# A change to a kernel

A Trainium2 kernel in raw Bass. Each change is traced through the code before it is run; then its result is given, and at the end why.

## The inputs

From the reference program:

~~~python
kernel_name = 'mk_vit_tower_d1_tok_img1024_r4_315dd4'
~~~

The reference program's inputs, by name, type and shape:

~~~text
x: float32 [32, 64, 64, 3]
L0_tok_weight: float32 [256, 768]
L0_attn_Wq: float32 [256, 1024]
L0_attn_Wk: float32 [256, 1024]
L0_attn_Wv: float32 [256, 1024]
L0_attn_Wo: float32 [1024, 256]
L0_attn_bo: float32 [256]
L0_ffn_gate_w: float32 [256, 8]
L0_ffn_gate_b: float32 [8]
L0_ffn_w1: float32 [8, 256, 512]
L0_ffn_b1: float32 [8, 512]
L0_ffn_w2: float32 [8, 256, 512]
L0_ffn_b2: float32 [8, 512]
L0_ffn_wg: float32 [8, 512, 512]
L0_ffn_bg: float32 [8, 512]
L0_ffn_w3: float32 [8, 512, 256]
L0_ffn_b3: float32 [8, 256]
~~~

## The kernel

This version passes the check below. Parts that the changes do not touch are left out, as marked.

~~~python
import concourse.bass as bass
from concourse import mybir
from contextlib import ExitStack
def vit_block_kernel(
    nc: bass.Bass,
    patches: bass.AP,
    tok_w: bass.AP,
    wq: bass.AP,
    wk: bass.AP,
    wv: bass.AP,
    wo: bass.AP,
    bo: bass.AP,
    gate_w: bass.AP,
    gate_b: bass.AP,
    expert_w: bass.AP,
    b3: bass.AP,
    slot_rows: bass.AP,
    out: bass.AP,
    ffn: int,
):
    f32 = mybir.dt.float32
    f32r = mybir.dt.float32r
# ... lines 23 to 25 left out
    ALU = mybir.AluOpType
    ACT = mybir.ActivationFunctionType
    AX = mybir.AxisListType
    P = 128
    TT, _, DC, _ = patches.shape
    TOK = TT * P
    H = tok_w.shape[1]
    HC = H // P
    INNER = wq.shape[1]
    DH = 64
    HEADS = INNER // DH
    IC = INNER // P
    SEQ = 16
    QUAD = 32
    NQ = P // QUAD
    E = gate_w.shape[1]
    TOPK = 2
    FC = ffn // P
    F = ffn
    EW = expert_w.shape[2]
    O_W1, O_W2, O_WG = 0, HC * F, 2 * HC * F
    O_B1 = O_WG + FC * F
    O_B2 = O_B1 + FC
    O_W3 = O_B2 + FC
    O_BG = O_W3 + FC * H
    OVER = (TOK * TOPK - 1) // P
    BLOCKS = E + OVER
    ITERS = BLOCKS + 1
    EXTRA = ITERS + 2 - E
    SCALE = 1.0 / ((1.0 / H ** 0.5) * (DC * P) ** 0.5)
    EPS = 1e-5
    BETA = 1.0 / DH ** 0.5
    MASKED = -3.0e38
    CONSTS = 21
    ctx = ExitStack()
    with ctx:
        def sb(name, shape, dt=f32):
            return ctx.enter_context(nc.sbuf_tensor(name, shape, dt))
        def sem(name):
            return ctx.enter_context(nc.semaphore(name))
        early = sb("early", [P, DC * (TOK + H)])
        x_sb = early[:, 0:DC * TOK].rearrange("p (t c n) -> p t c n", t=TT, c=DC)
        tw_sb = early[:, DC * TOK:DC * (TOK + H)].rearrange("p (c h) -> p c h", c=DC)
        x2s = early[:, 0:F].rearrange("p (c n) -> p c n", c=FC)
        zT, sT = (early[:, a * F:(a + 2) * F].rearrange("p (b c n) -> p b c n", b=2, c=FC) for a in (1, 3))
        o_tok = early[:, 0:2 * INNER].rearrange("p (a n) -> p a n", a=2)
        ysb = early[:, 5 * F:5 * F + 2 * H].rearrange("p (a h) -> p a h", a=2)
        wv_parts = sb("wv_parts", [P, 2, HC, INNER], f32r)
        wo_sb = sb("wo_sb", [P, IC, H])
        qT = sb("qT", [P, IC, TOK])
        kT = sb("kT", [P, IC, TOK])
        v_sb = sb("v_sb", [P, TT, INNER])
        oT = sb("oT", [P, IC, TOK])
        ysel = qT[:, 0:TOPK * TT * H // TOK, :].rearrange("p a n -> p (a n)").rearrange("p (k t h) -> p k t h", k=TOPK, t=TT)
        bo_sb = sb("bo_sb", [P, H])
        gw_sb = sb("gw_sb", [P, HC, E])
        gb_sb = sb("gb_sb", [P, E])
        b3_sb = sb("b3_sb", [P, 2, H])
        hbuf = sb("hbuf", [P, TT, H])
        nrm = sb("nrm", [P, TT, H])
        stats = sb("stats", [P, TT, 6])
        mv = sb("mv", [P, TT, 2])
        vare = sb("vare", [P, TT])
        halved = sb("halved", [P, TT])
        newton = sb("newton", [P, TT, 8])
        rough = sb("rough", [P, TT], i32)
        rstd = sb("rstd", [P, TT])
        nT = sb("nT", [P, HC, TOK])
        mask = sb("mask", [P, QUAD])
        sc = sb("sc", [P, TT, HEADS, QUAD])
# ... lines 96 to 129 left out
        gdiff = sb("gdiff", [P, TT])
        gth = sb("gth", [P, TT])
        prob = sb("prob", [P, TOPK, TT])
        rank = sb("rank", [P, TT, E])
        rank_b = sb("rank_b", [P, 2, TT])
        nrm_parts = sb("nrm_parts", [P, 2, TT, H], f32r)
        rel = sb("rel", [P, TOPK, TT])
        onehot = sb("onehot", [P, TT, 2 * P], f32r)
        table_in = sb("table_in", [P, 1])
        eps_c = sb("eps_c", [P, 1])
        zrow = sb("zrow", [P, H])
        xT = sb("xT", [P, HC, 2 * P])
        wv_raw = qT[:, 0:HC * INNER // TOK].rearrange("p a n -> p (a n)").rearrange("p (c n) -> p c n", c=HC)
        wq_raw, wk_raw = (oT[:, a * HC * INNER // TOK:(a + 1) * HC * INNER // TOK].rearrange("p a n -> p (a n)").rearrange("p (c n) -> p c n", c=HC)
                          for a in range(2))
        with nc.sbuf_tensor("wq_parts", [P, 2, HC, INNER], f32r) as wq_parts, \
                nc.sbuf_tensor("wk_parts", [P, 2, HC, INNER], f32r) as wk_parts, \
                nc.sbuf_tensor("nT_parts", [P, 2, HC, TOK], f32r) as nT_parts:
            pass
        ew = sb("ew", [P, 2, EW])
        psA = ctx.enter_context(nc.psum_tensor("psA", [P, 2, 512], f32))
        psB = ctx.enter_context(nc.psum_tensor("psB", [P, 2, 512], f32))
        psC = ctx.enter_context(nc.psum_tensor("psC", [P, 4, 512], f32))
        p_x1, p_x2, p_gat, p_g, p_y = psA[:, 0, :], psA[:, 1, :], psB[:, 0, :], psB[:, 1, :], psC[:, 0, 0:H]
        x_loaded = [sem(f"x_loaded{t}") for t in range(TT)]
        tw_loaded, wv_loaded, wq_loaded, wk_loaded, wo_loaded, small_loaded = (
            sem(n) for n in ("tw_loaded", "wv_loaded", "wq_loaded", "wk_loaded", "wo_loaded", "small_loaded"))
        w12_loaded, wg_loaded, w3_loaded = ([sem(f"{n}{i}") for i in range(2)] for n in ("w12_loaded", "wg_loaded", "w3_loaded"))
        const_ready = sem("const_ready")
        tok_done, h_ready, stats_done, var_ready, newton_ready, root_ready, rstd_ready, nrm_ready, nTp_done, nT_ready, nTh_ready, nTl_ready = (
            sem(n) for n in ("tok_done", "h_ready", "stats_done", "var_ready", "newton_ready", "root_ready", "rstd_ready", "nrm_ready", "nTp_done", "nT_ready", "nTh_ready", "nTl_ready"))
        v_done, v_evac, q_done, q_evac, k_done, k_evac = (
            sem(n) for n in ("v_done", "v_evac", "q_done", "q_evac", "k_done", "k_evac"))
        sc_done, sc_evac, mx_ready, sub_ready, exp_ready, rs_ready, rr_ready, p_ready, pT_ready = (
            sem(n) for n in ("sc_done", "sc_evac", "mx_ready", "sub_ready", "exp_ready", "rs_ready", "rr_ready", "p_ready", "pT_ready"))
        pv_done, o_ready, oTp_done, oT_ready, wo_done, hb_ready = (
            sem(n) for n in ("pv_done", "o_ready", "oTp_done", "oT_ready", "wo_done", "hb_ready"))
        lg_done, lg_ready, m8_ready, ix_ready, pick_ready, both_ready, absent_ready, cum_done, route, table_ready, slots_ready = (
            sem(n) for n in ("lg_done", "lg_ready", "m8_ready", "ix_ready", "pick_ready", "both_ready", "absent_ready", "cum_done", "route", "table_ready", "slots_ready"))
        prob_step, gth_ready = sem("prob_step"), sem("gth_ready")
        wvh_ready, wvl_ready, wqh_ready, wql_ready, wkh_ready, wkl_ready = (
            sem(n) for n in ("wvh_ready", "wvl_ready", "wqh_ready", "wql_ready", "wkh_ready", "wkl_ready"))
        h1_ready, ixf_ready = sem("h1_ready"), sem("ixf_ready")
        rel_ready, hot_part, hot_ready, gat_done, xT_ready, up2_done, up_done, x2_ready, z_ready = (
            sem(n) for n in ("rel_ready", "hot_part", "hot_ready", "gat_done", "xT_ready", "up2_done", "up_done", "x2_ready", "z_ready"))
        g_done, s_ready, y_done, y_ready, rank_ready, nh_ready, nl_ready = (
            sem(n) for n in ("g_done", "s_ready", "y_done", "y_ready", "rank_ready", "nh_ready", "nl_ready"))
        y_stored = [sem(f"y_stored{i}") for i in range(2)]
        ysel_loaded = [sem(f"ysel_loaded{i}") for i in range(TT)]
        rows_zeroed = sem("rows_zeroed")
        rel_renewed = sem("rel_renewed")
        mix_ready, out_ready, out_stored = sem("mix_ready"), sem("out_ready"), sem("out_stored")
        block = ctx.enter_context(nc.Block())
        PARTS = ((0, 0), (1, 0), (0, 1))
        def half(weights, a):
            return weights[:, :, a * INNER // 2:(a + 1) * INNER // 2]
        def fixed(b):
            return isinstance(b, int)
        def at_least(engine, signal, count):
            if not fixed(count) or count >= 1:
                engine.wait_ge(signal, count)
        def guarded(engine, n_blocks, block_no, stage, *args):
            if fixed(block_no) and block_no < E:
                if block_no >= 0:
                    stage(block_no, *args)
            else:
                with engine.If(n_blocks > block_no):
                    stage(block_no, *args)
        @block.sync
        def _(sp):
            sp.dma_start(tw_sb[:], tok_w.rearrange("(c p) h -> p c h", p=P)).then_inc(tw_loaded, 16)
            for t in range(TT):
                sp.dma_start(x_sb[:, t], patches[t]).then_inc(x_loaded[t], 16)
            sp.dma_start(wv_raw, wv.rearrange("(c p) n -> p c n", p=P)).then_inc(wv_loaded, 16)
            sp.dma_start(wq_raw, wq.rearrange("(c p) n -> p c n", p=P)).then_inc(wq_loaded, 16)
            sp.dma_start(wk_raw, wk.rearrange("(c p) n -> p c n", p=P)).then_inc(wk_loaded, 16)
            sp.dma_start(wo_sb[:], wo.rearrange("(c p) n -> p c n", p=P)).then_inc(wo_loaded, 16)
            def expert(b):
                return b if fixed(b) else sp.value_load(etabi[0:1, bass.ds(b, 1)], min_val=0, max_val=E - 1)
            def load(e, par, lo, hi, signal):
                sp.dma_start(ew[:, par, lo:hi], expert_w[bass.ds(e, 1), :, lo:hi].rearrange("e p n -> (e p) n")
                             ).then_inc(signal[par], 16)
            def load_w12(b, par):
                load(expert(b), par, 0, O_WG, w12_loaded)
            def load_wg(b, par):
                load(expert(b), par, O_WG, O_W3, wg_loaded)
            def load_w3(b, par):
                e = expert(b)
                load(e, par, O_W3, EW, w3_loaded)
                sp.dma_start(b3_sb[:, par], b3[bass.ds(e, 1), :].rearrange("e h -> (e h)").partition_broadcast(P)
                             ).then_inc(w3_loaded[par], 16)
            sp.wait_ge(q_done, IC)
            sp.wait_ge(k_done, IC)
            sp.wait_ge(v_done, TT)
            for b in range(2):
                load_w12(b, b)
                load_wg(b, b)
                load_w3(b, b)
            def next_w12(b, par):
                sp.wait_ge(up_done, b - 1)
                load_w12(b, par)
            def next_wg(b, par):
                sp.wait_ge(g_done, b - 1)
                load_wg(b, par)
            def next_w3(b, par):
                sp.wait_ge(y_ready, b - 1)
                load_w3(b, par)
            def store_y(b, par):
                sp.wait_ge(y_ready, b + 1)
                sp.dma_start(slot_rows[bass.ds(b * P, P), :], ysb[:, par]).then_inc(y_stored[par], 16)
            sp.wait_ge(rows_zeroed, 16)
            def turn(k, par, n_blocks=None):
                guarded(sp, n_blocks, k + 2, next_w12, par)
                if not fixed(k) or k >= 1:
                    guarded(sp, n_blocks, k + 1, next_wg, 1 - par)
                guarded(sp, n_blocks, k - 2, store_y, par)
                if not fixed(k) or k >= 2:
                    guarded(sp, n_blocks, k, next_w3, par)
            for k in range(4):
                turn(k, k % 2)
            sp.wait_ge(table_ready, 1)
            n_blocks = sp.value_load(nbi[0:1, 0:1], min_val=E, max_val=BLOCKS)
            with sp.Fori(2, ITERS // 2) as i:
                for par in range(2):
                    turn(2 * i + par, par, n_blocks)
            guarded(sp, n_blocks, BLOCKS - 1, store_y, (BLOCKS - 1) % 2)
            for t in range(TT):
                sp.wait_ge(out_ready, t + 1)
                sp.dma_start(out[t * P:(t + 1) * P, :], hbuf[:, t]).then_inc(out_stored, 16)
            sp.wait_ge(out_stored, 16 * TT)
        @block.gpsimd
        def _(pool):
            nc.gpsimd.memset(ident[:], 0.0).then_inc(const_ready, 1)
            nc.gpsimd.memset(tri[:], 1.0).then_inc(const_ready, 1)
            nc.gpsimd.memset(ones[:], 1.0).then_inc(const_ready, 1)
            nc.gpsimd.memset(mask[:], 0.0).then_inc(const_ready, 1)
            nc.gpsimd.memset(zero8[:], 0.0).then_inc(const_ready, 1)
            nc.gpsimd.iota(iotai[:], pattern=[[1, P]], base=0, channel_multiplier=0).then_inc(const_ready, 1)
            nc.gpsimd.iota(prowi[:], pattern=[[0, 1]], base=0, channel_multiplier=1).then_inc(const_ready, 1)
            nc.gpsimd.memset(eps_c[:], EPS).then_inc(const_ready, 1)
            nc.gpsimd.memset(zrow[:], 0.0).then_inc(const_ready, 1)
            pool.wait_ge(const_ready, 9)
            nc.gpsimd.affine_select(out=ident[:], in_=ident[:], compare_op=ALU.not_equal, fill=1.0, base=0,
                                    pattern=[[-1, P]], channel_multiplier=1).then_inc(const_ready, 1)
            pool.wait_ge(const_ready, 10)
            nc.gpsimd.affine_select(out=tri[:], in_=tri[:], compare_op=ALU.is_gt, fill=0.0, base=0,
                                    pattern=[[1, P]], channel_multiplier=-1).then_inc(const_ready, 1)
            for q in range(NQ):
                m = mask[q * QUAD:(q + 1) * QUAD, :]
                pool.wait_ge(const_ready, 11 + q)
                nc.gpsimd.affine_select(out=m, in_=m, compare_op=ALU.is_ge, fill=MASKED, base=0,
                                        pattern=[[-1, QUAD]], channel_multiplier=1).then_inc(const_ready, 1)
            for q in range(NQ):
                m = mask[q * QUAD:(q + 1) * QUAD, 0:SEQ]
                pool.wait_ge(const_ready, 15 + q)
                nc.gpsimd.affine_select(out=m, in_=m, compare_op=ALU.is_gt, fill=MASKED, base=SEQ,
                                        pattern=[[0, SEQ]], channel_multiplier=-1).then_inc(const_ready, 1)
            pool.wait_ge(const_ready, 19)
            nc.gpsimd.tensor_copy(iota[:], iotai[:]).then_inc(const_ready, 1)
            pool.wait_ge(const_ready, 20)
            nc.gpsimd.tensor_copy(prow[:, 0:1], prowi[:]).then_inc(const_ready, 1)
            for raw, parts, highs, signal in ((wv_raw, wv_parts, wvh_ready, wvl_ready), (wk_raw, wk_parts, wkh_ready, wkl_ready)):
                for a in range(2):
                    pool.wait_ge(highs, a + 1)
                    nc.gpsimd.tensor_tensor(half(parts[:, 1], a), half(raw, a), half(parts[:, 0], a).bitcast(f32), ALU.subtract
                                            ).then_inc(signal, 1)
            pool.wait_ge(table_ready, 1)
            n_blocks = pool.value_load(nbi[0:1, 0:1], min_val=E, max_val=BLOCKS)
            def stored(b):
                pool.wait_ge(y_stored[b % 2], 16 * (b // 2 + 1))
            for b in range(E - 2, BLOCKS):
                guarded(pool, n_blocks, b, stored)
            pool.wait_ge(slots_ready, 1)
            for t in range(TT):
                for k in range(TOPK):
                    nc.gpsimd.indirect_dma_start(
                        out=ysel[:, k, t, :], out_offset=None, in_=slot_rows,
                        in_offset=bass.IndirectOffsetOnAxis(ap=sloti[:, k, t:t + 1], axis=0),
                        bounds_check=BLOCKS * P - 1, oob_is_err=True).then_inc(ysel_loaded[t], 16)
        @block.scalar
        def _(act):
            act.dma_start(bo_sb[:], bo.partition_broadcast(P)).then_inc(small_loaded, 16)
            act.dma_start(gw_sb[:], gate_w.rearrange("(c p) e -> p c e", p=P)).then_inc(small_loaded, 16)
            act.dma_start(gb_sb[:], gate_b.partition_broadcast(P)).then_inc(small_loaded, 16)
            act.wait_ge(const_ready, CONSTS)
            act.dma_start(slot_rows[E * P:BLOCKS * P, :].rearrange("(b p) h -> p b h", p=P),
                          zrow[:].rearrange("p (a h) -> p a h", a=1).broadcast_to([P, OVER, H])).then_inc(rows_zeroed, 16)
            def transposed_out(n, bank):
                act.wait_ge(nTp_done, n + 1)
                t = n % TT
                nc.scalar.activation(nT[:, :, t * P:(t + 1) * P], bank[:, t % 2, 0:HC * P].rearrange("p (c n) -> p c n", c=HC),
                                     ACT.Copy).then_inc(nT_ready, 1)
            def weights_high(raw, parts, a, loaded, signal):
                act.wait_ge(loaded, 16)
                nc.scalar.activation(half(parts[:, 0], a), half(raw, a), ACT.Copy).then_inc(signal, 1)
            def transposed_high(t):
                act.wait_ge(nTp_done, t + 1)
                nc.scalar.activation(nT_parts[:, 0, :, t * P:(t + 1) * P], psB[:, t % 2, 0:HC * P].rearrange("p (c n) -> p c n", c=HC),
                                     ACT.Copy).then_inc(nTh_ready, 1)
            for t in range(TT):
                act.wait_ge(tok_done, t + 1)
                nc.scalar.activation(hbuf[:, t], psA[:, t % 2, 0:H], ACT.Copy, scale=SCALE).then_inc(h_ready, 1)
                act.wait_ge(var_ready, t + 1)
                nc.scalar.activation(newton[:, t, 0:1], mv[:, t, 1:2], ACT.Sqrt, bias=eps_c[:]).then_inc(root_ready, 1)
# ... lines 334 to 340 left out
            transposed_high(3)
            weights_high(wk_raw, wk_parts, 0, wk_loaded, wkh_ready)
            weights_high(wq_raw, wq_parts, 1, wq_loaded, wqh_ready)
            weights_high(wk_raw, wk_parts, 1, wk_loaded, wkh_ready)
            for c in range(IC):
                act.wait_ge(q_done, c + 1)
                nc.scalar.activation(qT[:, c], psC[:, 2 - 2 * (c % 2), :], ACT.Copy, scale=BETA).then_inc(q_evac, 1)
            nc.scalar.activation(table_in[:], eps_c[:], ACT.Exp)
            def exponentials(t):
                act.wait_ge(sub_ready, t + 1)
                nc.scalar.activation(sc[:, t], sc[:, t], ACT.Exp).then_inc(exp_ready, 1)
            def heads_out(t):
                act.wait_ge(pv_done, t + 1)
                at_least(act, oTp_done, t - 1)
                nc.scalar.activation(o_tok[:, t % 2, 0:512], psC[:, 2, :], ACT.Copy).then_inc(o_ready, 1)
            def heads_transposed(t):
                act.wait_ge(oTp_done, t + 1)
                nc.scalar.activation(oT[:, 0:4, t * P:(t + 1) * P], psB[:, 0, :].rearrange("p (c n) -> p c n", c=4), ACT.Copy
                                     ).then_inc(oT_ready, 1)
            def values_out(t, bank):
                act.wait_ge(v_done, t + 1)
                nc.scalar.activation(v_sb[:, t], psC[:, bank:bank + 2, :].rearrange("p a n -> p (a n)"), ACT.Copy
                                     ).then_inc(v_evac, 1)
            exponentials(0)
# ... lines 365 to 382 left out
            def x_out(b):
                act.wait_ge(gat_done, b // 2 + 1)
                nc.scalar.activation(xT[:].rearrange("p c n -> p (c n)"), p_gat, ACT.Copy).then_inc(xT_ready, 1)
            def x2_out(b, par):
                act.wait_ge(up2_done, b + 1)
                act.wait_ge(wg_loaded[par], 8 * (b - par) + 16)
                at_least(act, z_ready, b)
                for c in range(FC):
                    nc.scalar.activation(x2s[:, c], p_x2[:, c * P:(c + 1) * P], ACT.Identity, bias=ew[:, par, O_B2 + c:O_B2 + c + 1]
                                         ).then_inc(x2_ready, 1)
            def silu(b, par):
                act.wait_ge(g_done, b + 1)
                act.wait_ge(w3_loaded[par], 16 * (b - par) + 32)
                at_least(act, y_done, b - 1)
                for c in range(FC):
                    nc.scalar.activation(sT[:, par, c], p_g[:, c * P:(c + 1) * P], ACT.Silu, bias=ew[:, par, O_BG + c:O_BG + c + 1]
                                         ).then_inc(s_ready, 1)
            def turn(k, par, n_blocks=None):
                guarded(act, n_blocks, k, x2_out, par)
                if par == 1:
                    guarded(act, n_blocks, k + 1, x_out)
                guarded(act, n_blocks, k - 1, silu, 1 - par)
            x_out(0)
            for k in range(4):
                turn(k, k % 2)
            act.wait_ge(prob_step, 1)
            nc.scalar.activation(gth[:], gdiff[:], ACT.Tanh, scale=0.5).then_inc(gth_ready, 1)
            act.wait_ge(table_ready, 1)
            n_blocks = act.value_load(nbi[0:1, 0:1], min_val=E, max_val=BLOCKS)
            with act.Fori(2, ITERS // 2) as i:
                for par in range(2):
                    turn(2 * i + par, par, n_blocks)
        @block.vector
        def _(dve):
            def layer_norm(n, source_ready, source_count):
                t = n % TT
                dve.wait_ge(source_ready, source_count)
                nc.vector.bn_stats(stats[:, t], hbuf[:, t]).then_inc(stats_done, 1)
                dve.wait_ge(stats_done, n + 1)
                nc.vector.bn_aggr(mv[:, t], stats[:, t]).then_inc(var_ready, 1)
# ... lines 423 to 438 left out
                def step(i, instruction):
                    instruction.then_inc(newton_ready, 1)
                    dve.wait_ge(newton_ready, base + i)
# ... lines 442 to 458 left out
            def normalise(n):
                t = n % TT
                dve.wait_ge(rstd_ready, n + 1)
                nc.vector.tensor_scalar(nrm[:, t], hbuf[:, t], mv[:, t, 0:1], rstd[:, t:t + 1], ALU.subtract, ALU.mult
                                        ).then_inc(nrm_ready, 1)
            def values_out(t):
                dve.wait_ge(v_done, t + 1)
                nc.vector.tensor_copy(v_sb[:, t], psC[:, 2 * (t % 2):2 * (t % 2) + 2, :].rearrange("p a n -> p (a n)")
                                      ).then_inc(v_evac, 1)
            def transposed_low(t):
                dve.wait_ge(nTh_ready, t + 1)
                at = slice(t * P, (t + 1) * P)
                nc.vector.tensor_tensor(nT_parts[:, 1, :, at], psB[:, t % 2, 0:HC * P].rearrange("p (c n) -> p c n", c=HC),
                                        nT_parts[:, 0, :, at].bitcast(f32), ALU.subtract).then_inc(nTl_ready, 1)
            def wq_low(a):
                dve.wait_ge(wqh_ready, a + 1)
                nc.vector.tensor_tensor(half(wq_parts[:, 1], a), half(wq_raw, a), half(wq_parts[:, 0], a).bitcast(f32), ALU.subtract
                                        ).then_inc(wql_ready, 1)
# ... lines 477 to 485 left out
            values_out(0)
            dve.wait_ge(small_loaded, 48)
            for t in range(TT):
                nc.vector.tensor_tensor(hbuf[:, t], hbuf[:, t], bo_sb[:], ALU.add).then_inc(hb_ready, 1)
            dve.wait_ge(const_ready, CONSTS)
            nc.vector.tensor_scalar(sbase[:], iota[:, 0:E], float(P), None, ALU.mult).then_inc(route, 1)
            for c in range(IC):
                dve.wait_ge(k_done, c + 1)
                nc.vector.tensor_copy(kT[:, c], psC[:, 3 - 2 * (c % 2), :]).then_inc(k_evac, 1)
            def scores_out(t):
                dve.wait_ge(sc_done, 1)
                nc.vector.tensor_tensor(sc[:, t].rearrange("p (u c) k -> p u c k", u=2),
                                        (psA, psB)[t // 2][:, :, t % 2 * IC * QUAD:(t % 2 + 1) * IC * QUAD].rearrange("p u (c k) -> p u c k", c=IC),
                                        mask[:].rearrange("p (a b k) -> p a b k", a=1, b=1).broadcast_to([P, 2, IC, QUAD]),
                                        ALU.add).then_inc(sc_evac, 1)
            def shift(t):
                dve.wait_ge(sc_evac, t + 1)
                nc.vector.tensor_reduce(mx[:, t], sc[:, t], AX.X, ALU.max).then_inc(mx_ready, 1)
                dve.wait_ge(mx_ready, t + 1)
                nc.vector.tensor_tensor(sc[:, t], sc[:, t], mx[:, t].rearrange("p (h a) -> p h a", a=1).broadcast_to([P, HEADS, QUAD]),
                                        ALU.subtract).then_inc(sub_ready, 1)
            def probabilities(t):
                dve.wait_ge(exp_ready, t + 1)
                nc.vector.tensor_reduce(rs[:, t], sc[:, t], AX.X, ALU.add).then_inc(rs_ready, 1)
                dve.wait_ge(rs_ready, t + 1)
                nc.vector.reciprocal(rr[:, t], rs[:, t]).then_inc(rr_ready, 1)
                dve.wait_ge(rr_ready, t + 1)
                nc.vector.tensor_tensor(sc[:, t], sc[:, t], rr[:, t].rearrange("p (h a) -> p h a", a=1).broadcast_to([P, HEADS, QUAD]),
                                        ALU.mult).then_inc(p_ready, 1)
                dve.wait_ge(p_ready, t + 1)
                at_least(dve, pv_done, t - 1)
                nc.vector.transpose(pT[:, t % 2].rearrange("p h k -> p (h k)"), sc[:, t].rearrange("p h k -> p (h k)")
                                    ).then_inc(pT_ready, 1)
            def heads_out(t):
                dve.wait_ge(pv_done, t + 1)
                at_least(dve, oTp_done, t - 1)
                nc.vector.tensor_copy(o_tok[:, t % 2, 512:1024], psC[:, 3, :]).then_inc(o_ready, 1)
            def heads_transposed(t):
                dve.wait_ge(oTp_done, t + 1)
                nc.vector.tensor_copy(oT[:, 4:8, t * P:(t + 1) * P], psB[:, 1, :].rearrange("p (c n) -> p c n", c=4)
                                      ).then_inc(oT_ready, 1)
            def hidden_out(t):
                dve.wait_ge(wo_done, t + 1)
                if t == 0:
                    dve.wait_ge(hb_ready, TT)
                nc.vector.tensor_tensor(hbuf[:, t], psC[:, t % 2, 0:H], hbuf[:, t], ALU.add).then_inc(h1_ready, 1)
                layer_norm(TT + t, h1_ready, t + 1)
            def norm_parts(t):
                dve.wait_ge(nrm_ready, TT + t + 1)
                nc.vector.tensor_copy(nrm_parts[:, 0, t], nrm[:, t]).then_inc(nh_ready, 1)
                dve.wait_ge(nh_ready, t + 1)
                nc.vector.tensor_tensor(nrm_parts[:, 1, t], nrm[:, t], nrm_parts[:, 0, t].bitcast(f32), ALU.subtract
                                        ).then_inc(nl_ready, 1)
            scores_out(0)
            shift(0)
# ... lines 541 to 590 left out
            def step(instruction):
                chain[0] += 1
                instruction.then_inc(route, 1)
                dve.wait_ge(route, chain[0])
            cumulated = psC[:, 2, 0:TT * E].rearrange("p (t e) -> p t e", t=TT)
            def over_experts(tile):
                return tile.rearrange("p (a e) -> p a e", a=1).broadcast_to([P, TT, E])
            def of_token(slots):
                for k in range(TOPK):
                    nc.vector.tensor_tensor(pickslot[:, k], pick[:, k], slots, ALU.mult).then_inc(route, 1)
                    chain[0] += 1
                dve.wait_ge(route, chain[0])
            dve.wait_ge(cum_done, 1)
            dve.wait_ge(absent_ready, TT)
            nc.vector.tensor_tensor(rank[:], cumulated, absent[:], ALU.add).then_inc(rank_ready, 1)
            def build_onehot(b, par):
                dve.wait_ge(rank_ready, 1)
                at_least(dve, gat_done, b // 2)
                nc.vector.tensor_copy(rank_b[:, par], rank[:, :, bass.ds(b, 1)].rearrange("p t a -> p (t a)")).then_inc(rel_ready, 1)
                dve.wait_ge(rel_ready, b + 1)
                for t in range(TT):
                    nc.vector.tensor_scalar(onehot[:, t, par * P:(par + 1) * P], iota[:], rank_b[:, par, t:t + 1], None, ALU.is_equal
                                            ).then_inc(hot_ready, 1)
            def build_over_onehot(b, par):
                dve.wait_ge(rel_ready, b + 1)
                dve.wait_ge(gat_done, b // 2)
                for t in range(TT):
                    nc.vector.tensor_scalar(onehot[:, t, par * P:(par + 1) * P], iota[:], rel[:, 0, t:t + 1], None, ALU.is_equal
                                            ).then_inc(hot_part, 1)
                for t in range(TT):
                    dve.wait_ge(hot_part, TT * (b - E) + t + 1)
                    nc.vector.scalar_tensor_tensor(onehot[:, t, par * P:(par + 1) * P], iota[:], rel[:, 1, t:t + 1], onehot[:, t, par * P:(par + 1) * P].bitcast(f32),
                                                   ALU.is_equal, ALU.add).then_inc(hot_ready, 1)
                dve.wait_ge(hot_ready, TT * (b + 1))
                nc.vector.tensor_scalar(rel[:], rel[:], -float(P), None, ALU.add).then_inc(rel_ready, 1)
            def gated(b, par):
                dve.wait_ge(up_done, b + 1)
                at_least(dve, g_done, b - 1)
                for c in range(FC):
                    dve.wait_ge(x2_ready, FC * b + c + 1)
                    multiplied = nc.vector.scalar_tensor_tensor(zT[:, par, c], p_x1[:, c * P:(c + 1) * P], ew[:, par, O_B1 + c:O_B1 + c + 1],
                                                                x2s[:, c], ALU.add, ALU.mult)
                multiplied.then_inc(z_ready, 1)
            def y_out(b, par):
                dve.wait_ge(y_done, b + 1)
                dve.wait_ge(w3_loaded[par], 16 * (b - par) + 32)
                if not fixed(b) or b >= 2:
                    dve.wait_ge(y_stored[par], 8 * (b - par))
                nc.vector.tensor_tensor(ysb[:, par], p_y, b3_sb[:, par], ALU.add).then_inc(y_ready, 1)
            def pair_of(b, onehots):
                onehots(b, 0)
                onehots(b + 1, 1)
            def turn(k, par, onehots, n_blocks=None):
                guarded(dve, n_blocks, k, gated, par)
                if par == 0:
                    guarded(dve, n_blocks, k + 2, pair_of, onehots)
                guarded(dve, n_blocks, k - 2, y_out, par)
            build_onehot(0, 0)
            build_onehot(1, 1)
            step(nc.vector.tensor_copy(pos[:, TT], psC[:, 2, TT * E:(TT + 1) * E]))
            count = pos[:, TT]
            step(nc.vector.tensor_scalar(wk8[:, 0], count, float(P), None, ALU.is_gt))
            step(nc.vector.scalar_tensor_tensor(wk8[:, 1], count, float(2 * P), wk8[:, 0], ALU.is_gt, ALU.add))
            step(nc.vector.scalar_tensor_tensor(wk8[:, 2], count, float(3 * P), wk8[:, 1], ALU.is_gt, ALU.add))
            step(nc.vector.tensor_tensor_scan(cum[:], wk8[:, 2], zero8[:], 0.0, ALU.add, ALU.add))
            step(nc.vector.tensor_scalar(nbf[:], cum[:, E - 1:E], float(E), None, ALU.add))
# ... lines 657 to 664 left out
            nc.vector.tensor_copy(etabi[:], etab[:]).then_inc(table_ready, 1)
            step(nc.vector.tensor_tensor(obase[:], cum[:], wk8[:, 2], ALU.subtract))
            step(nc.vector.tensor_scalar(obase[:], obase[:], float(P), float((E - 1) * P), ALU.mult, ALU.add))
            step(nc.vector.tensor_tensor(obase[:], obase[:], sbase[:], ALU.subtract))
            step(nc.vector.tensor_scalar(over8[:], cumulated, float(P), None, ALU.is_ge))
            step(nc.vector.tensor_tensor(over8[:], over8[:], over_experts(obase[:]), ALU.mult))
# ... lines 671 to 674 left out
            nc.vector.tensor_copy(sloti[:], slotf[:]).then_inc(slots_ready, 1)
            nc.vector.tensor_tensor(gdiff[:], m8[:, :, 0], m8[:, :, 1], ALU.subtract).then_inc(prob_step, 1)
            n_blocks = dve.value_load(nbi[0:1, 0:1], min_val=E, max_val=BLOCKS)
            for k in range(4):
                turn(k, k % 2, build_onehot)
            with dve.Fori(2, E // 2 - 1) as i:
                for par in range(2):
                    turn(2 * i + par, par, build_onehot, n_blocks)
            nc.vector.tensor_scalar(rel[:], slotf[:], -float(E * P), None, ALU.add).then_inc(rel_ready, 1)
            with dve.Fori(E // 2 - 1, ITERS // 2) as i:
                for par in range(2):
                    turn(2 * i + par, par, build_over_onehot, n_blocks)
            guarded(dve, n_blocks, BLOCKS - 1, y_out, (BLOCKS - 1) % 2)
            dve.wait_ge(gth_ready, 1)
            nc.vector.tensor_scalar(prob[:, 0], gth[:], 0.5, 0.5, ALU.mult, ALU.add).then_inc(prob_step, 1)
            nc.vector.tensor_scalar(prob[:, 1], gth[:], -0.5, 0.5, ALU.mult, ALU.add).then_inc(prob_step, 1)
            dve.wait_ge(prob_step, 3)
            for t in range(TT):
                dve.wait_ge(ysel_loaded[t], 16 * TOPK)
                nc.vector.scalar_tensor_tensor(hbuf[:, t], ysel[:, 0, t], prob[:, 0, t:t + 1], hbuf[:, t], ALU.mult, ALU.add
                                               ).then_inc(mix_ready, 1)
                dve.wait_ge(mix_ready, t + 1)
                nc.vector.scalar_tensor_tensor(hbuf[:, t], ysel[:, 1, t], prob[:, 1, t:t + 1], hbuf[:, t], ALU.mult, ALU.add
                                               ).then_inc(out_ready, 1)
        @block.tensor
        def _(pe):
            mm = nc.tensor.matmul
            pe.wait_ge(tw_loaded, 16)
            for t in range(TT):
                pe.wait_ge(x_loaded[t], 16)
                if t >= 2:
                    pe.wait_ge(h_ready, t - 1)
                for c in range(DC):
                    last = mm(psA[:, t % 2, 0:H], x_sb[:, t, c], tw_sb[:, c], start=(c == 0), stop=(c == DC - 1))
                last.then_inc(tok_done, 1)
            pe.wait_ge(const_ready, CONSTS)
            def transposes(n, bank):
                t = n % TT
                pe.wait_ge(nrm_ready, n + 1)
                at_least(pe, nTl_ready if n < TT else nT_ready, t - 1)
                for c in range(HC):
                    last = nc.tensor.transpose(bank[:, t % 2, c * P:(c + 1) * P], nrm[:, t, c * P:(c + 1) * P], ident[:])
                last.then_inc(nTp_done, 1)
            def values(t, a):
                bank = 2 * (t == 1) + a
                if a == 0:
                    pe.wait_ge(nTl_ready, t + 1)
                    if t == 1:
                        pe.wait_ge(q_evac, IC - 1)
                        pe.wait_ge(k_evac, IC - 1)
                    if t == 2:
                        pe.wait_ge(q_evac, IC)
                        pe.wait_ge(k_evac, IC)
                    if t == 3:
                        pe.wait_ge(v_evac, 3)
                if t == 0:
                    pe.wait_ge(wvl_ready, a + 1)
                for n, (w, x) in enumerate(PARTS):
                    for c in range(HC):
                        last = mm(psC[:, bank, :], nT_parts[:, x, c, t * P:(t + 1) * P], half(wv_parts[:, w], a)[:, c],
                                  start=(n == 0 and c == 0), stop=(n == 2 and c == HC - 1))
                if a == 1:
                    last.then_inc(v_done, 1)
            for t in range(TT - 1):
                transposes(t, psB)
# ... lines 740 to 743 left out
            def project(c, parts, split, bank, done, evacuated):
                if c == 1:
                    pe.wait_ge(v_evac, 1)
                elif c >= 2:
                    pe.wait_ge(evacuated, c - 1)
                pe.wait_ge(split, 1 if c < IC // 2 else 2)
                for n, (w, x) in enumerate(PARTS):
                    for a in range(HC):
                        last = mm(psC[:, bank, :], parts[:, w, a, c * P:(c + 1) * P], nT_parts[:, x, a, :],
                                  start=(n == 0 and a == 0), stop=(n == 2 and a == HC - 1))
                last.then_inc(done, 1)
            def scores(c):
                pe.wait_ge(q_evac, c + 1)
# ... lines 757 to 759 left out
                for t in range(TT):
                    for j in range(NQ):
                        tok = slice(t * P + j * QUAD, t * P + (j + 1) * QUAD)
                        for u in range(2):
                            last = mm((psA, psB)[t // 2][j * QUAD:(j + 1) * QUAD, u, (t % 2 * IC + c) * QUAD:(t % 2 * IC + c + 1) * QUAD],
                                      qT[u * DH:(u + 1) * DH, c, tok], kT[u * DH:(u + 1) * DH, c, tok], start=True, stop=True)
                if c == IC - 1:
                    last.then_inc(sc_done, 1)
            for c in range(IC):
                project(c, wq_parts, wql_ready, 2 - 2 * (c % 2), q_done, q_evac)
# ... lines 770 to 772 left out
            def weigh_values(t, j):
                if j == 0:
                    pe.wait_ge(pT_ready, t + 1)
                    pe.wait_ge(v_evac, max(t, 1) + 1)
                    at_least(pe, o_ready, 2 * t)
                quad = slice(j * QUAD, (j + 1) * QUAD)
                for h in range(HEADS):
                    last = mm(psC[quad, 2 + h // IC, (h % IC) * DH:(h % IC + 1) * DH],
                              pT[quad, t % 2, (h % 2) * IC + h // 2, :], v_sb[quad, t, h * DH:(h + 1) * DH],
                              start=True, stop=True)
                if j == NQ - 1:
                    last.then_inc(pv_done, 1)
            def transpose_heads(t):
                pe.wait_ge(o_ready, 2 * t + 2)
                if t == 0:
                    pe.wait_ge(sc_evac, TT)
                at_least(pe, oT_ready, 2 * t)
                for c in range(IC):
                    last = nc.tensor.transpose(psB[:, c // 4, (c % 4) * P:(c % 4 + 1) * P], o_tok[:, t % 2, c * P:(c + 1) * P], ident[:])
                last.then_inc(oTp_done, 1)
            def project_out(t, c0, c1):
                if c0 == 0:
                    pe.wait_ge(oT_ready, 2 * t + 2)
                    if t == 0:
                        pe.wait_ge(v_evac, TT)
                        pe.wait_ge(wo_loaded, 16)
                    at_least(pe, h1_ready, t - 1)
                for c in range(c0, c1):
                    last = mm(psC[:, t % 2, 0:H], oT[:, c, t * P:(t + 1) * P], wo_sb[:, c], start=(c == 0), stop=(c == IC - 1))
                if c1 == IC:
                    last.then_inc(wo_done, 1)
            def logits(t0, t1):
                pe.wait_ge(nT_ready, t1)
                for t in range(t0, t1):
                    for c in range(HC):
                        last = mm(psC[:, 3, t * E:(t + 1) * E], nT[:, c, t * P:(t + 1) * P], gw_sb[:, c],
                                  start=(c == 0), stop=(c == HC - 1))
                last.then_inc(lg_done, 1)
            scores(IC - 1)
            values(1, 0)
# ... lines 813 to 815 left out
            for t in range(TT):
# ... lines 817 to 833 left out
                transpose_heads(t)
            pe.wait_ge(small_loaded, 48)
            logits(0, TT // 2)
            project_out(TT - 1, 0, 3)
# ... lines 838 to 841 left out
            for t in range(TT + 1):
                pe.wait_ge(both_ready, min(t + 1, TT))
                for a in range(min(t + 1, TT)):
                    last = mm(psC[:, 2, t * E:(t + 1) * E], tri[:] if a == t else ones[:], both[:, a],
                              start=(a == 0), stop=(a == min(t, TT - 1)))
            last.then_inc(cum_done, 1)
            def gather(b):
                pe.wait_ge(hot_ready, TT * (b + 2))
                if fixed(b) and b == 0:
                    pe.wait_ge(nl_ready, TT)
                at_least(pe, xT_ready, b // 2)
                for c in range(HC):
                    for part in range(2):
                        for t in range(TT):
                            last = mm(p_gat[:, c * 2 * P:(c + 1) * 2 * P], nrm_parts[:, part, t, c * P:(c + 1) * P], onehot[:, t],
                                      start=(part == 0 and t == 0), stop=(part == 1 and t == TT - 1))
                last.then_inc(gat_done, 1)
            def up(b, par):
                pe.wait_ge(xT_ready, (b - par) // 2 + 1)
                pe.wait_ge(w12_loaded[par], 8 * (b - par) + 16)
                at_least(pe, z_ready, b)
                for bank, matrix in ((p_x2, O_W2), (p_x1, O_W1)):
                    for f in range(FC):
                        for c in range(HC):
                            at = matrix + c * F + f * P
                            last = mm(bank[:, f * P:(f + 1) * P], ew[:, par, at:at + P], xT[:, c, par * P:(par + 1) * P],
                                      start=(c == 0), stop=(c == HC - 1))
                    last.then_inc(up2_done if bank is p_x2 else up_done, 1)
            def gate(b, par):
                pe.wait_ge(z_ready, b + 1)
                pe.wait_ge(wg_loaded[par], 8 * (b - par) + 16)
                at_least(pe, s_ready, FC * b)
                for g in range(FC):
                    for c in range(FC):
                        at = O_WG + c * F + g * P
                        last = mm(p_g[:, g * P:(g + 1) * P], ew[:, par, at:at + P], zT[:, par, c], start=(c == 0), stop=(c == FC - 1))
                last.then_inc(g_done, 1)
            def down(b, par):
                pe.wait_ge(s_ready, FC * (b + 1))
                pe.wait_ge(w3_loaded[par], 16 * (b - par) + 32)
                at_least(pe, y_ready, b)
                for c in range(FC):
                    last = mm(p_y, sT[:, par, c], ew[:, par, O_W3 + c * H:O_W3 + (c + 1) * H], start=(c == 0), stop=(c == FC - 1))
                last.then_inc(y_done, 1)
            def turn(k, par, n_blocks=None):
                guarded(pe, n_blocks, k, up, par)
                guarded(pe, n_blocks, k - 2, down, par)
                if par == 1:
                    guarded(pe, n_blocks, k + 1, gather)
                guarded(pe, n_blocks, k - 1, gate, 1 - par)
            gather(0)
            for k in range(4):
                turn(k, k % 2)
            pe.wait_ge(table_ready, 1)
            n_blocks = pe.value_load(nbi[0:1, 0:1], min_val=E, max_val=BLOCKS)
            with pe.Fori(2, ITERS // 2) as i:
                for par in range(2):
                    turn(2 * i + par, par, n_blocks)
            guarded(pe, n_blocks, BLOCKS - 1, down, (BLOCKS - 1) % 2)
def kernel(**inputs):
    import numpy as _np
    import concourse.bacc as _bacc
    from concourse import mybir as _mybir
    from concourse.bass_utils import run_bass_kernel_spmd as _run
    P, PATCH = 128, 16
    x = _np.asarray(inputs["x"])
# ... lines 908 to 913 left out
    def chunks(name):
        w = _np.asarray(inputs["L0_ffn_" + name])
        return w.reshape(e, w.shape[1] // P, P, w.shape[2]).transpose(0, 2, 1, 3).reshape(e, P, -1)
    def columns(name):
        return _np.asarray(inputs["L0_ffn_" + name]).reshape(e, -1, P).transpose(0, 2, 1)
    laid = {
        "patches": pt,
        "tok_w": _np.asarray(inputs["L0_tok_weight"]).T,
        "wq": inputs["L0_attn_Wq"], "wk": inputs["L0_attn_Wk"], "wv": inputs["L0_attn_Wv"],
        "wo": inputs["L0_attn_Wo"], "bo": inputs["L0_attn_bo"],
# ... lines 924 to 930 left out
    for name, a in laid.items():
        a = _np.ascontiguousarray(a)
        arrays[f"in_{name}"] = a
        args.append(nc.dram_tensor(f"in_{name}", a.shape, _mybir.dt.from_np(a.dtype), kind="ExternalInput").ap())
    blocks = e + (2 * tokens - 1) // P
    args.append(nc.dram_tensor("slot_rows", (blocks * P, h), _mybir.dt.float32, kind="Internal").ap())
    args.append(nc.dram_tensor("out_0", (tokens, h), _mybir.dt.float32, kind="ExternalOutput").ap())
# ... lines 938 to 941 left out
~~~

## The check

Each version is built for the chip and then run in the instruction-level simulator with its race detector on. The run must end, and the outputs must be finite and agree with the reference within bounds. A version can fail by a data race, a semaphore race, a deadlock, NaN or inf, wrong values, a read of memory that it has not written, or a refusal by the build. The simulator fills memory that was never written with NaN and refuses most reads of bytes that still belong to an earlier tile.

## Change 1, to the kernel above

~~~diff
--- before.py
+++ after.py
@@ -67,14 +67,11 @@
         x_sb = early[:, 0:DC * TOK].rearrange("p (t c n) -> p t c n", t=TT, c=DC)
         tw_sb = early[:, DC * TOK:DC * (TOK + H)].rearrange("p (c h) -> p c h", c=DC)
         x2s = early[:, 0:F].rearrange("p (c n) -> p c n", c=FC)
-        zT, sT = (early[:, a * F:(a + 2) * F].rearrange("p (b c n) -> p b c n", b=2, c=FC) for a in (1, 3))
         o_tok = early[:, 0:2 * INNER].rearrange("p (a n) -> p a n", a=2)
         ysb = early[:, 5 * F:5 * F + 2 * H].rearrange("p (a h) -> p a h", a=2)
         wv_parts = sb("wv_parts", [P, 2, HC, INNER], f32r)
         wo_sb = sb("wo_sb", [P, IC, H])
         qT = sb("qT", [P, IC, TOK])
-        kT = sb("kT", [P, IC, TOK])
-        v_sb = sb("v_sb", [P, TT, INNER])
         oT = sb("oT", [P, IC, TOK])
         ysel = qT[:, 0:TOPK * TT * H // TOK, :].rearrange("p a n -> p (a n)").rearrange("p (k t h) -> p k t h", k=TOPK, t=TT)
         bo_sb = sb("bo_sb", [P, H])
@@ -139,6 +136,12 @@
         eps_c = sb("eps_c", [P, 1])
         zrow = sb("zrow", [P, H])
         xT = sb("xT", [P, HC, 2 * P])
+        with nc.sbuf_tensor("kT", [P, IC, TOK], f32) as kT, nc.sbuf_tensor("v_sb", [P, TT, INNER], f32) as v_sb:
+            pass
+        w3_parts = sb("w3_parts", [P, 2, 2, FC, H], f32r)
+        sT_parts = sb("sT_parts", [P, 2, 2, FC, P], f32r)
+        sT = sb("sT", [P, 2, FC, P])
+        zT = sb("zT", [P, 2, FC, P])
         wv_raw = qT[:, 0:HC * INNER // TOK].rearrange("p a n -> p (a n)").rearrange("p (c n) -> p c n", c=HC)
         wq_raw, wk_raw = (oT[:, a * HC * INNER // TOK:(a + 1) * HC * INNER // TOK].rearrange("p a n -> p (a n)").rearrange("p (c n) -> p c n", c=HC)
                           for a in range(2))
@@ -152,8 +155,9 @@
         psC = ctx.enter_context(nc.psum_tensor("psC", [P, 4, 512], f32))
         p_x1, p_x2, p_gat, p_g, p_y = psA[:, 0, :], psA[:, 1, :], psB[:, 0, :], psB[:, 1, :], psC[:, 0, 0:H]
         x_loaded = [sem(f"x_loaded{t}") for t in range(TT)]
-        tw_loaded, wv_loaded, wq_loaded, wk_loaded, wo_loaded, small_loaded = (
-            sem(n) for n in ("tw_loaded", "wv_loaded", "wq_loaded", "wk_loaded", "wo_loaded", "small_loaded"))
+        x0_loaded, tw_loaded = ([sem(f"{n}{g}") for g in range(3)] for n in ("x0_loaded", "tw_loaded"))
+        wv_loaded, wq_loaded, wk_loaded, wo_loaded, small_loaded = (
+            sem(n) for n in ("wv_loaded", "wq_loaded", "wk_loaded", "wo_loaded", "small_loaded"))
         w12_loaded, wg_loaded, w3_loaded = ([sem(f"{n}{i}") for i in range(2)] for n in ("w12_loaded", "wg_loaded", "w3_loaded"))
         const_ready = sem("const_ready")
         tok_done, h_ready, stats_done, var_ready, newton_ready, root_ready, rstd_ready, nrm_ready, nTp_done, nT_ready, nTh_ready, nTl_ready = (
@@ -172,8 +176,8 @@
         h1_ready, ixf_ready = sem("h1_ready"), sem("ixf_ready")
         rel_ready, hot_part, hot_ready, gat_done, xT_ready, up2_done, up_done, x2_ready, z_ready = (
             sem(n) for n in ("rel_ready", "hot_part", "hot_ready", "gat_done", "xT_ready", "up2_done", "up_done", "x2_ready", "z_ready"))
-        g_done, s_ready, y_done, y_ready, rank_ready, nh_ready, nl_ready = (
-            sem(n) for n in ("g_done", "s_ready", "y_done", "y_ready", "rank_ready", "nh_ready", "nl_ready"))
+        g_done, s_ready, sh_ready, sl_ready, w3h_ready, w3l_ready, y_done, y_ready, rank_ready, nh_ready, nl_ready = (
+            sem(n) for n in ("g_done", "s_ready", "sh_ready", "sl_ready", "w3h_ready", "w3l_ready", "y_done", "y_ready", "rank_ready", "nh_ready", "nl_ready"))
         y_stored = [sem(f"y_stored{i}") for i in range(2)]
         ysel_loaded = [sem(f"ysel_loaded{i}") for i in range(TT)]
         rows_zeroed = sem("rows_zeroed")
@@ -197,8 +201,12 @@
                     stage(block_no, *args)
         @block.sync
         def _(sp):
-            sp.dma_start(tw_sb[:], tok_w.rearrange("(c p) h -> p c h", p=P)).then_inc(tw_loaded, 16)
-            for t in range(TT):
+            for g in range(3):
+                cs = slice(g * DC // 3, (g + 1) * DC // 3)
+                sp.dma_start(x_sb[:, 0, cs], patches[0, :, cs]).then_inc(x0_loaded[g], 16)
+                sp.dma_start(tw_sb[:, cs], tok_w[g * DC // 3 * P:(g + 1) * DC // 3 * P].rearrange("(c p) h -> p c h", p=P)
+                             ).then_inc(tw_loaded[g], 16)
+            for t in range(1, TT):
                 sp.dma_start(x_sb[:, t], patches[t]).then_inc(x_loaded[t], 16)
             sp.dma_start(wv_raw, wv.rearrange("(c p) n -> p c n", p=P)).then_inc(wv_loaded, 16)
             sp.dma_start(wq_raw, wq.rearrange("(c p) n -> p c n", p=P)).then_inc(wq_loaded, 16)
@@ -393,15 +401,22 @@
             def silu(b, par):
                 act.wait_ge(g_done, b + 1)
                 act.wait_ge(w3_loaded[par], 16 * (b - par) + 32)
-                at_least(act, y_done, b - 1)
+                at_least(act, sl_ready, b - 1)
                 for c in range(FC):
                     nc.scalar.activation(sT[:, par, c], p_g[:, c * P:(c + 1) * P], ACT.Silu, bias=ew[:, par, O_BG + c:O_BG + c + 1]
                                          ).then_inc(s_ready, 1)
+            def high_parts(b, par):
+                act.wait_ge(s_ready, FC * (b + 1))
+                at_least(act, y_done, b - 1)
+                nc.scalar.activation(sT_parts[:, par, 0], sT[:, par], ACT.Copy).then_inc(sh_ready, 1)
+                nc.scalar.activation(w3_parts[:, par, 0].rearrange("p c h -> p (c h)"), ew[:, par, O_W3:O_BG], ACT.Copy
+                                     ).then_inc(w3h_ready, 1)
             def turn(k, par, n_blocks=None):
                 guarded(act, n_blocks, k, x2_out, par)
                 if par == 1:
                     guarded(act, n_blocks, k + 1, x_out)
                 guarded(act, n_blocks, k - 1, silu, 1 - par)
+                guarded(act, n_blocks, k - 1, high_parts, 1 - par)
             x_out(0)
             for k in range(4):
                 turn(k, k % 2)
@@ -637,10 +652,20 @@
                 if not fixed(b) or b >= 2:
                     dve.wait_ge(y_stored[par], 8 * (b - par))
                 nc.vector.tensor_tensor(ysb[:, par], p_y, b3_sb[:, par], ALU.add).then_inc(y_ready, 1)
+            def low_parts(b, par):
+                dve.wait_ge(sh_ready, b + 1)
+                at_least(dve, y_done, b - 1)
+                nc.vector.tensor_tensor(sT_parts[:, par, 1], sT[:, par], sT_parts[:, par, 0].bitcast(f32), ALU.subtract
+                                        ).then_inc(sl_ready, 1)
+                dve.wait_ge(w3h_ready, b + 1)
+                nc.vector.tensor_tensor(w3_parts[:, par, 1].rearrange("p c h -> p (c h)"), ew[:, par, O_W3:O_BG],
+                                        w3_parts[:, par, 0].bitcast(f32).rearrange("p c h -> p (c h)"), ALU.subtract
+                                        ).then_inc(w3l_ready, 1)
             def pair_of(b, onehots):
                 onehots(b, 0)
                 onehots(b + 1, 1)
             def turn(k, par, onehots, n_blocks=None):
+                guarded(dve, n_blocks, k - 2, low_parts, par)
                 guarded(dve, n_blocks, k, gated, par)
                 if par == 0:
                     guarded(dve, n_blocks, k + 2, pair_of, onehots)
@@ -684,6 +709,7 @@
             with dve.Fori(E // 2 - 1, ITERS // 2) as i:
                 for par in range(2):
                     turn(2 * i + par, par, build_over_onehot, n_blocks)
+            guarded(dve, n_blocks, BLOCKS - 1, low_parts, (BLOCKS - 1) % 2)
             guarded(dve, n_blocks, BLOCKS - 1, y_out, (BLOCKS - 1) % 2)
             dve.wait_ge(gth_ready, 1)
             nc.vector.tensor_scalar(prob[:, 0], gth[:], 0.5, 0.5, ALU.mult, ALU.add).then_inc(prob_step, 1)
@@ -699,12 +725,15 @@
         @block.tensor
         def _(pe):
             mm = nc.tensor.matmul
-            pe.wait_ge(tw_loaded, 16)
             for t in range(TT):
-                pe.wait_ge(x_loaded[t], 16)
+                if t >= 1:
+                    pe.wait_ge(x_loaded[t], 16)
                 if t >= 2:
                     pe.wait_ge(h_ready, t - 1)
                 for c in range(DC):
+                    if t == 0 and c % (DC // 3) == 0:
+                        pe.wait_ge(tw_loaded[c // (DC // 3)], 16)
+                        pe.wait_ge(x0_loaded[c // (DC // 3)], 16)
                     last = mm(psA[:, t % 2, 0:H], x_sb[:, t, c], tw_sb[:, c], start=(c == 0), stop=(c == DC - 1))
                 last.then_inc(tok_done, 1)
             pe.wait_ge(const_ready, CONSTS)
@@ -877,11 +906,12 @@
                         last = mm(p_g[:, g * P:(g + 1) * P], ew[:, par, at:at + P], zT[:, par, c], start=(c == 0), stop=(c == FC - 1))
                 last.then_inc(g_done, 1)
             def down(b, par):
-                pe.wait_ge(s_ready, FC * (b + 1))
-                pe.wait_ge(w3_loaded[par], 16 * (b - par) + 32)
+                pe.wait_ge(sl_ready, b + 1)
+                pe.wait_ge(w3l_ready, b + 1)
                 at_least(pe, y_ready, b)
-                for c in range(FC):
-                    last = mm(p_y, sT[:, par, c], ew[:, par, O_W3 + c * H:O_W3 + (c + 1) * H], start=(c == 0), stop=(c == FC - 1))
+                for n, (w, x) in enumerate(PARTS):
+                    for c in range(FC):
+                        last = mm(p_y, sT_parts[:, par, x, c], w3_parts[:, par, w, c], start=(n == 0 and c == 0), stop=(n == 2 and c == FC - 1))
                 last.then_inc(y_done, 1)
             def turn(k, par, n_blocks=None):
                 guarded(pe, n_blocks, k, up, par)
~~~

### Trace

1. The diff, hunk by hunk.
   - zT and sT leave `early`. kT and v_sb leave their early slots.
   - kT and v_sb are opened and closed in a `with`. Then w3_parts, sT_parts, sT and zT are allocated, before the wq/wk/nT parts.
   - Semaphores: x0_loaded[3], tw_loaded[3], sh_ready, sl_ready, w3h_ready, w3l_ready.
   - SP: tile 0 of x and tok_w are loaded in three chunk groups.
   - ACT: silu's reuse wait changes to sl_ready. A new `high_parts` runs after silu in each turn.
   - DVE: a new `low_parts` at the head of each turn, and once after the loops.
   - PE: token matmul waits per group. `down` uses three f32r products of parts into p_y (psC bank 0).

2. Sizes. The printed views fit TT=4, TOK=512, H=256 (HC=2), INNER=1024 (IC=8), DC=6, F=512 (FC=4), E=8. Then OVER=7, BLOCKS=15, ITERS=16. O_W3 = 2048+2048+8 = 4104, O_BG = 4104+1024 = 5128, EW = 5132.

3. Space and overlay. kT is 8·512·4 = 16384 B and v_sb is 4·1024·4 = 16384 B, 32768 together. After the `with` come w3_parts 2·2·4·256·4 = 16384, sT_parts 2·2·4·128·4 = 8192, sT 4096 and zT 4096, again 32768. So w3_parts covers kT exactly, and sT_parts, sT and zT cover v_sb exactly. The wq/wk/nT parts start past them, so they do not collide with kT or v_sb, which live at the same time. ew (41056 B) still covers those parts (40960 B). The total does not grow.

4. Can zT land on v_sb while v_sb is live? First write: gated(0) after `dve.wait_ge(up_done, b + 1)`. up(0) is issued on PE after every `weigh_values`, and the Trainium skill states in its TensorE page that matmuls start and complete in program order. v_sb's writers were awaited by PE through v_evac up to TT. That wait closes both the read and the writes.

5. sT and sT_parts on v_sb. silu(0) waits g_done ≥ 1, later still on PE. high_parts(0) waits s_ready ≥ 4, after silu. low_parts(0) waits sh_ready ≥ 1. All follow the last v_sb read. w3_parts on kT: kT is read only by `scores`, issued on PE before `up`. ACT knows g_done before it writes part 0, and DVE knows w3h_ready before part 1. Some lines of scores are left out; the printed matmul there is kT's reader.

6. The regions left in `early`: x2s at 0..512 and ysb at 2560..3072 keep their addresses. o_tok is 0..2048. Nothing new is placed there, so removing zT and sT only frees bytes.

7. The split load. g=0: cs = 0:2, tok_w rows 0:256; g=1: 2:4, rows 256:512; g=2: 4:6, rows 512:768. `g * DC // 3 * P` evaluates left to right, giving 0, 256, 512. Shapes are [128,2,128] for x and [128,2,256] for tok_w. PE at t=0 waits at c = 0, 2, 4 on groups 0, 1, 2, each semaphore receiving one DMA's full 16. For t = 1..3 all of tw_sb has been awaited, and x_loaded[t] covers x. x_loaded[0] has neither increment nor printed wait. Each chunk is awaited before its matmul.

8. Does high_parts read loaded weights? `ew[:, par, O_W3:O_BG]` is 1024 columns in (c h) order, as the old `O_W3 + c * H` read it. silu on the same queue has just waited `w3_loaded[par]` at 16·(b−par)+32: 32 for b=0 and 1, 64 for b=2, 256 for b=14. DVE reads the same bytes after w3h_ready, behind that ACT wait. Both are ordered with the DMA.

9. Can next_w3 overwrite W3 while it is being split? next_w3(2,0) waits y_ready ≥ 1, thus y_out(0), thus y_done ≥ 1. down(0) waited w3l_ready ≥ 1, and that instruction waited w3h_ready ≥ 1. Both readers have finished. At b=14, y_ready ≥ 13 gives y_out(12) and the same chain.

10. Reuse of sT. silu(2) writes slot 0 after sl_ready ≥ 1: low_parts(0) has read sT[:,0], and it waited sh_ready ≥ 1, so high_parts(0) has read it too. For b=9, sl_ready ≥ 8 is low_parts(7), same parity. The removed y_done wait is no longer needed here, since `down` does not read sT.

11. Reuse of the parts. high_parts(2) waits y_done ≥ 1: down(0) finished reading slot 0, and down(0) had waited sl_ready and w3l_ready, so DVE's reads of part 0 are done. low_parts(2) waits y_done ≥ 1 before writing part 1. The copy to w3_parts comes after the same wait on the same queue.

12. Same-engine reads after writes: high_parts reads sT after `act.wait_ge(s_ready, FC * (b + 1))`, and s_ready is incremented by all four activations. low_parts reads only ACT's output and the DMA's. Neither leans on pipeline order.

13. PE `down(b)`: sl_ready ≥ b+1 and w3l_ready ≥ b+1 imply both high parts. `at_least(pe, y_ready, b)` protects p_y from y_out(b−1). start is on n=0, c=0 and stop on n=2, c=3, so twelve matmuls form one group in bank 0. PARTS gives high·high, low weight·high, high weight·low. Both operands are f32r, written as f32r by ACT and DVE, shapes [128,128] and [128,256]. Values stay finite and near fp32.

14. Deadlock? Turn k: DVE has low(k−2), gated(k), pair, y_out(k−2). ACT has x2_out(k), x_out, silu(k−1), high(k−1). PE has up(k), down(k−2), gather, gate(k−1). Turn 2: DVE low(0) needs high(0) from ACT turn 1, which needs gate(0) from PE turn 1, which needs gated(0) from DVE turn 0. PE down(0) needs low(0). ACT silu(1) in turn 2 needs no sl count. Turn 3: silu(2) needs sl_ready ≥ 1 and high(2) needs y_done ≥ 1, both of turn 2. Middle trip k=8: low(6) needs high(6) (ACT turn 7) and y_done ≥ 5 (PE turn 7); silu(7) needs sl_ready ≥ 6, low(5) of DVE turn 7; down(6) needs y_ready ≥ 6, y_out(5) of turn 7. Every edge points to an earlier turn or to an earlier place in the same turn; no cycle appears.

15. Ends of the loops. ACT's k runs to 15, so high runs to b=14. DVE's loops cover k = 4..5 and 6..15, low to 13, then low(14,0) and y_out(14,0) after the loops, in that order. PE runs down(14,0) after its loop. All are guarded by n_blocks > b, so with fewer blocks all engines skip the same ones. In turns 0 and 1, k−2 is negative and fixed, hence skipped.

16. Semaphore ownership: sh and w3h are incremented only by ACT, sl and w3l only by DVE, once per block. No mixed increments can meet a wait. Nine more semaphores stay below the 256 on the core, of which some are reserved.

17. Operands: new DVE ops are SBUF only, all starting at partition 0, so the differing-quadrant hang does not arise. ACT's Copy is legal SBUF to SBUF. `bitcast(f32).rearrange` acts on a contiguous 1024-column slice.

18. Weighing. No fault was found. The riskiest access is the placement of sT_parts, sT and zT over v_sb with w3_parts over kT; `dve.wait_ge(up_done, b + 1)` and `act.wait_ge(g_done, b + 1)` close it, and W3's refill is closed by next_w3's y_ready wait. The forecast is that the version passes; what remains is the unseen lines.

Verdict before the run: it passes the check (chance of passing: 88 in 100).

### Result

The version passed the check.

## Why change 1 passed

A near version failed with a data race:

~~~text
RaceCondition: Single-core race (core 0)
WRITE(v_sb) without proper synchronization with prior op WRITE(ew) that updates w12_loaded0 to 16, but this WRITE only waited on w12_loaded0 >= 0. The prior op is SDMA packets on HWDGE queue of SP (qSPDynamicHW) engines 0,1,2,3,4,5,6,7,8,9,10,11,12,13,14,15 (#13 on engine 0).
Prior Instruction I-68 :  SP DMACopy wait:S[v_done]>=4 out=[dt.float32@ew_set:[[10264, 128], [1, 2048]]] in=[dt.float32@in_expert_w_set:[[5132, 128], [1, 2048]]] queue=qSPDynamicHW mode=Copy oob_is_err=True cce_op=AluOpType.bypass single_packet=False ant_dge_precooked=True  update:S[w12_loaded0]+=16
[cut]
~~~

From that version to this one:

~~~diff
--- before.py
+++ after.py
@@ -68,5 +68,4 @@
         tw_sb = early[:, DC * TOK:DC * (TOK + H)].rearrange("p (c h) -> p c h", c=DC)
         x2s = early[:, 0:F].rearrange("p (c n) -> p c n", c=FC)
-        zT = early[:, F:3 * F].rearrange("p (b c n) -> p b c n", b=2, c=FC)
         o_tok = early[:, 0:2 * INNER].rearrange("p (a n) -> p a n", a=2)
         ysb = early[:, 5 * F:5 * F + 2 * H].rearrange("p (a h) -> p a h", a=2)
@@ -143,4 +142,5 @@
         sT_parts = sb("sT_parts", [P, 2, 2, FC, P], f32r)
         sT = sb("sT", [P, 2, FC, P])
+        zT = sb("zT", [P, 2, FC, P])
         wv_raw = qT[:, 0:HC * INNER // TOK].rearrange("p a n -> p (a n)").rearrange("p (c n) -> p c n", c=HC)
         wq_raw, wk_raw = (oT[:, a * HC * INNER // TOK:(a + 1) * HC * INNER // TOK].rearrange("p a n -> p (a n)").rearrange("p (c n) -> p c n", c=HC)
~~~

The easiest place to break is the start of `ew`, not the new parts. SP issues the first expert loads after `sp.wait_ge(v_done, TT)`. That says the last value matmuls finished, not that `v_sb` was evacuated: both `values_out` helpers wait `v_done` first and raise `v_evac` afterwards. So `ew` must share no byte with `v_sb`.

Here the arrays placed from kT's start are `w3_parts` 16384, `sT_parts` 8192, `sT` 4096 and `zT` 4096 bytes per partition. Their sum, 32768, equals kT plus `v_sb`, so `ew` begins exactly where `v_sb` ends. The line that keeps this is `zT = sb("zT", [P, 2, FC, P])`.

In the near version `zT` was a view of `early`. `ew` began 4096 bytes lower, on `v_sb[:, 3]` (1024 floats). I-68, waiting only `v_done>=4`, writes 2048 floats of `ew` slot 0 across that row. The message reports its race with a WRITE(v_sb). That instruction is cut; it is likely the evacuation for t = 3.

The deciding rule comes from the code's addresses and waits and from the message: an SP DMA's write and another engine's write to the same bytes need a wait between them. The reuse of `v_sb` and kT by the new parts is ordered through `up_done` and `g_done`.

On a chip. No chip run of this version is shown, and a pass in the simulator leaves that open.

The trace in hindsight. Step 3 decided it: its sums, 32768 against 32768, put everything allocated later past `v_sb`. It applied this to the wq/wk/nT parts and did not say that SP's first `ew` load waits `v_done` and not `v_evac`, so the exact fit is what prevents the race. Step 18 named the parts over `v_sb` as riskiest, whereas the near run broke at `ew`.

Step 14 is false in "`y_done ≥ 5 (PE turn 7)`": the fifth `y_done` is down(4), issued in PE turn 6. The edge still points backwards.

Step 5 leaned partly on the left-out lines of `scores`, and said so. The pass settles the open doubts about deadlock and the unseen lines for the simulator only.

To carry over. When SBUF tensors are overlaid by allocation order, add up where each later tensor starts and compare every overlap's waits. A DMA that waits for the matmul (`v_done`) is not ordered with the evacuation that follows it (`v_evac`).
